# A change to a kernel

A Trainium2 kernel in Tile for eight cores. Each change is traced through the code before it is run; then its result is given, and at the end why.

## The inputs

From the reference program:

~~~python
kernel_name = 'mk_adj_preln_d4_adj_r2_abf3d5'
~~~

The reference program's inputs, by name, type and shape, before any split over the cores:

~~~text
x: bfloat16 [3327, 256]
adj: bfloat16 [3327, 3327]
L1_gnn_W_sa: bfloat16 [256, 256]
L1_gnn_a_sa: bfloat16 [1, 512]
L1_gnn_W_gcnb: bfloat16 [256, 256]
L1_gnn_b_gcnb: bfloat16 [256]
L1_gnn_Wa: bfloat16 [1, 512]
L1_gnn_ba: bfloat16 [1]
L1_gnn_Wb: bfloat16 [1, 512]
L1_gnn_bb: bfloat16 [1]
L2_gnn_Wq: bfloat16 [256, 256]
L2_gnn_bq: bfloat16 [256]
L2_gnn_Wk: bfloat16 [256, 256]
L2_gnn_bk: bfloat16 [256]
L2_gnn_Wv: bfloat16 [256, 256]
L2_gnn_bv: bfloat16 [256]
L3_gnn_W_stack: bfloat16 [2, 256, 512]
~~~

## The kernel

This version passes the check below. Parts that the changes do not touch are left out, as marked.

~~~python
from contextlib import contextmanager
import concourse.bass as bass
from concourse import mybir
F32 = mybir.dt.float32
BF = mybir.dt.bfloat16
ACT = mybir.ActivationFunctionType
ALU = mybir.AluOpType
AX = mybir.AxisListType
N = 3327
D = 256
OWN = 416
TW = [128, 128, 128, 32]
NJ = 26
EPS = 1e-5
GT = [[0, 1, 2, 3, 4, 5, 6], [8, 9, 10, 11, 12, 13, 14], [16, 17, 18, 19, 20, 21, 22], [7, 15, 23, 24, 25]]
SC = [(i * 512, 512) for i in range(6)] + [(3072, 255)]
# ... lines 17 to 27 stand in the diff
    def jts(self, c):
        return range(c * 8, c * 8 + 8) if c < 3 else range(24, 26)
    def ms(self):
        return self.psM.tile([128, 512], F32, name="m")
    def ss(self):
        return self.psS.tile([128, 512], F32, name="s")
    def msb(self):
        return self.psM.tile([128, 1024], BF, name="m")
    def setup(self):
        nc, sb, ins = self.nc, self.const, self.ins
# ... lines 38 to 41 left out
        self.ident = sb.tile([128, 128], BF, name="ident")
        nc.vector.tensor_scalar(self.ident[:], iota_r[:], iota_c[:, 0:1], None, ALU.is_equal)
        self.ident2 = sb.tile([128, 128], BF, name="ident2")
        nc.vector.tensor_scalar(self.ident2[:], iota_r[:], iota_c[:, 0:1], 2.0, ALU.is_equal, ALU.mult)
# ... lines 46 to 49 left out
        self.Gb = sb.tile([128, 32], BF, name="Gb")
# ... lines 51 to 56 left out
    def load_rows(self):
        nc, ins = self.nc, self.ins
        eng = nc.sync
        pid = eng.partition_id()
        r0 = eng.snap(pid * OWN)
        last = eng.snap((pid * 2911 + 2911) // 7)
        self.x16, self.adjr = [], []
        for t in range(4):
            self.x16.append(self.const.tile([128, D], BF, name=f"x16_{t}"))
# ... lines 66 to 70 left out
        eng.dma_start(out=self.x16[3][31:32, :], in_=ins["x"][bass.ds(last, 1), :])
# ... lines 72 to 78 left out
        nc, sb, ins = self.nc, self.const, self.ins
# ... lines 80 to 89 left out
        self.Wg = sb.tile([128, 2, 258], BF, name="Wg")
        q.dma_start(out=self.Wg[:, :, :256], in_=ins["L1_gnn_W_gcnb"][:, :].rearrange("(k p) e -> p k e", p=128))
        self.bab = sb.tile([128, 2], BF, name="bab")
        self.bg = sb.tile([128, 256], BF, name="bg")
# ... lines 94 to 98 left out
        self.Wk = nat("Wk", ins["L2_gnn_Wk"][:, :])
        self.Wv = nat("P", ins["L2_gnn_Wv"][:, :], self.Pp)
        q.dma_start(out=self.bv[:], in_=ins["L2_gnn_bv"][:].unsqueeze(0).broadcast_to([128, 256]))
        self.W1 = [nat(f"W3_{l}", ins["L3_gnn_W_stack"][l, :, :]) for l in range(2)]
    def tr(self, name, src, off):
        nc = self.nc
        ps = self.msb()
        o = self.work.tile([128, 2, 256], BF, name="PT", bufs=2) if name == "WsaT" else self.const.tile([128, 2, 256], BF, name=name)
        pv = ps[:, :512].rearrange("p (e d) -> p e d", e=2)
# ... lines 108 to 113 left out
    def prep_l1(self):
        nc, sb = self.nc, self.const
        pv = self.msb()
# ... lines 117 to 124 left out
        self.bqf = sb.tile([128, 2], F32, name="bqf")
        nc.vector.tensor_copy(self.bqf[:], vc[:, :, 6])
        WsaT = self.tr("WsaT", self.Wsa, 0)
        ps = self.ms()
        for kd in range(2):
            for ke in range(2):
                nc.tensor.matmul(ps[:, kd * 2:kd * 2 + 2], WsaT[:, ke, kd * 128:(kd + 1) * 128], av[:, ke, :],
                                 start=ke == 0, stop=ke == 1)
        wf = sb.tile([128, 2, 2], F32, name="wf")
        nc.vector.tensor_copy(wf[:], ps[:, 0:4].rearrange("p (k c) -> p k c", k=2))
        lo = sb.tile([128, 2, 2], F32, name="wlo")
        for c, s in ((0, 1), (2, 0)):
            nc.vector.tensor_copy(self.wv[:, :, c], wf[:, :, s])
            nc.vector.tensor_tensor(lo[:, :, s], wf[:, :, s], self.wv[:, :, c], ALU.subtract)
            nc.vector.tensor_copy(self.wv[:, :, c + 1], lo[:, :, s])
        self.wlr = sb.tile([128, 2, 2, 128], BF, name="wlr")
        for k in range(2):
            nc.vector.tensor_copy(self.wlr[:, k], self.wv[:, k, 2:4].unsqueeze(2).broadcast_to([128, 2, 128]))
    def prep_att(self):
        self.WqT = self.tr("WqT", self.Wq, 0)
        self.WvT = self.tr("WvT", self.Wv, 0)
        self.W2T = [self.tr(f"W2T_{l}", self.W1[l], 256) for l in range(2)]
    def ln_a(self, x, n):
        nc, w = self.nc, self.work
        st = w.tile([128, 6], F32, name="lnst")
        mv = w.tile([128, 2], F32, name="lnmv")
        nc.vector.bn_stats(st[:n], x)
        nc.vector.bn_aggr(mv[:n], st[:n])
        ve = w.tile([128, 1], F32, name="lnve")
        nc.vector.tensor_scalar(ve[:n], mv[:n, 1:2], EPS, None, ALU.add)
        rs = w.tile([128, 1], F32, name="lnrs")
        nc.gpsimd.tensor_tensor(rs[:n], ve[:n], self.pw[:n, 0:1], ALU.pow)
        xm = w.tile([128, D], F32, name="tm")
        nc.vector.tensor_scalar(xm[:n], x, mv[:n, 0:1], 0.0, ALU.subtract, ALU.max)
        return xm, rs
    def ln_b(self, xm, rs, out, n):
        self.nc.vector.tensor_scalar(out, xm[:n], rs[:n, 0:1], None, ALU.mult)
    def ln(self, x, out, n):
        xm, rs = self.ln_a(x, n)
        self.ln_b(xm, rs, out, n)
    @contextmanager
    def exchange(self, width, with_T):
        hg = [self.gat.tile([128, len(self.jts(c)), width], BF, name=f"hg_{c}") for c in range(4)]
        hTg = [self.gat.tile([128, 8, 2 * TW[c]], BF, name=f"hTg_{c}") for c in range(4)] if with_T else []
        outs = [g[:] for g in hg + hTg]
        with self.tc.collective(replica_groups=[list(range(8))], shared_outs=outs, sems=len(outs)) as cc:
            self.cc, self.nhg, self.nhTg = cc, hg, hTg
            yield
        self.hg, self.hTg = hg, hTg
    def send(self, t, h, hT=None):
        cc = self.cc
        if hT is not None:
            inc = cc.remote_dma_broadcast_einops(self.nhTg[t][:], hT, remote_sem=cc.sems[4 + t], repeat="R d f -> S d R f")
            cc.wait_inc(cc.sems[4 + t], inc, acquire=[self.nhTg[t][:]])
# ... lines 179 to 192 stand in the diff
        return self.hg[c][:, jt - c * 8, :]
    def layer0(self):
# ... lines 195 to 201 stand in the diff
            pend = []
            for t in range(5):
                if t < 4:
                    pend.append((t, self.ln_a(self.x16[t][:TW[t], :], TW[t])))
                if t:
                    u, (xm, rs) = pend.pop(0)
                    self.ln_b(xm, rs, hs[u][:TW[u], :256], TW[u])
                    self.send(u, hs[u][:TW[u], :])
    def layer0_adj(self):
        nc, w, tc = self.nc, self.work, self.tc
        self.adjT = self.const.tile([128, NJ, OWN], BF, name="adjT")
        self.maskT = self.big.tile([128, NJ, OWN], BF, name="maskT")
        self.x1 = [None] * 4
        self.tailc = [None] * 4
        for t in ORD:
            n = TW[t]
# ... lines 218 to 221 left out
            for c in ORD:
                jts = self.jts(c)
                ps = self.psT.tile([128, 8, 128], BF, name="pt")
                for ji, jt in enumerate(jts):
                    src = av[:, ji, c * 128:(c + 1) * 128] if c < 3 else tcol[:n, ji, :, :].rearrange("i r p -> i (r p)")
# ... lines 227 to 234 left out
    def tail_adj(self):
        nc = self.nc
        self.adjTt = self.const.tile([128, 7, 4, 32], BF, name="adjTt")
        pin = self.tc.keep_in_program_order
        pin(nc.gpsimd.memset(self.adjTt[:, 5:7, 3, :], 0.0))
        pin(nc.gpsimd.tensor_copy(self.adjTt[:, :, 0:3, :].rearrange("p u g i -> p g u i"),
                                  self.adjT[:, 0:24, 384:416].rearrange("p (g u) i -> p g u i", g=3)[:, :, 0:7, :]))
        pin(nc.gpsimd.tensor_copy(self.adjTt[:, 0:2, 3, :], self.adjT[:, 7:16:8, 384:416]))
        pin(nc.gpsimd.tensor_copy(self.adjTt[:, 2:5, 3, :], self.adjT[:, 23:26, 384:416]))
    def fold(self, dst_ps, parts, cols):
        for p, o in zip(parts, dst_ps):
            self.nc.tensor.matmul(o[:32, :cols], self.G[:], p[:, :cols], start=True, stop=True)
    def tail_mm(self, m, width):
        nc = self.nc
        ps = self.ms()
        for i, jt in enumerate(JORD):
            g = i % 4
            nc.tensor.matmul(ps[32 * g:32 * g + 32, :width], m[:, jt, 384:416], self.jslice(jt)[:, :width],
                             start=i < 4, stop=i >= NJ - 4, skip_group_check=True)
        return ps
    def layer0_rows(self):
        nc, w = self.nc, self.work
        self.SLb = self.big.tile([128, OWN], F32, name="SLb")
        self.sm = [None] * 4
        for t in ORD:
# ... lines 260 to 266 left out
            else:
                parts = []
                for i, m in enumerate((self.maskT, self.adjT)):
                    pp = self.tail_mm(m, 257)
                    sp = w.tile([128, 257], F32, name=("part0", "Pt")[i], bufs=1)
# ... lines 272 to 277 left out
                self.fold((psm, psa), parts, 257)
            mk = self.maskT[:, :, t * 128:t * 128 + n]
# ... lines 280 to 285 left out
            nc.vector.reciprocal(rn[:n], nrm[:n])
            tm = w.tile([128, 257], F32, name="tm")
            nc.scalar.activation(tm[:n], psm[:n, 0:257], ACT.Copy, scale=rn[:n, 0:1])
            nc.vector.tensor_tensor(tm[:n], tm[:n], psa[:n, 0:257], ALU.add)
            rd = w.tile([128, 1], F32, name="rd")
            nc.vector.reciprocal(rd[:n], tm[:n, 256:257])
            x1 = self.keep.tile([128, D], F32, name=f"xa_{t}")
            nc.vector.scalar_tensor_tensor(x1[:n], tm[:n, :256], rd[:n, 0:1], self.x16[t][:n, :], ALU.mult, ALU.add)
            self.x1[t] = x1
            self.publish1(t)
            nc.vector.tensor_scalar(mk, mk, 0.5, BIG, ALU.is_lt, ALU.mult)
# ... lines 297 to 303 stand in the diff
        ps = self.ms()
        for k in range(2):
            nc.tensor.matmul(ps[:n, 0:6], hT[:, k, :], self.wv[:, k, :], start=k == 0, stop=k == 1)
        s = self.keep.tile([128, 6], F32, name=f"sm_{t}")
        nc.vector.tensor_copy(s[:n], ps[:n, 0:6])
        nc.vector.tensor_tensor(s[:n, 0:1], s[:n, 0:1], s[:n, 1:2], ALU.add)
# ... lines 310 to 315 stand in the diff
        for k in range(2):
            for c in range(2):
                nc.tensor.matmul(ps[:, :n], self.wlr[:, k, c, :], hT[:, k, :], start=i == 0, stop=i == 3)
                i += 1
# ... lines 320 to 328 stand in the diff
            nc.vector.tensor_tensor(sr[:, :nj], self.hg[c][:, :, 258], self.hg[c][:, :, 259], ALU.add)
            srm = w.tile([128, 8], F32, name="srm")
            nc.vector.tensor_scalar(srm[:, :nj], sr[:, :nj], -0.01, None, ALU.mult)
            for ji, jt in enumerate(jts):
# ... lines 333 to 496 stand in the diff
        return hTg[c][:, :, k * 32:(k + 1) * 32].rearrange("d r (q p) -> d q r p", q=2)
    def arhs(self, t, c, r0, r1):
# ... lines 499 to 506 stand in the diff
        banks = [self.ss(), self.ss()]
        nc.vector.memset(banks[1][96:128, 127:384], -1e30)
# ... lines 509 to 536 stand in the diff
            nc.vector.tensor_reduce(nmb[:, b:b + 1], banks[b][:, :W2[b]], AX.X, ALU.max, negate=True)
        nm = w.tile([128, 1], F32, name="nmt")
        nc.vector.tensor_tensor(nm[:], nmb[:, 0:1], nmb[:, 1:2], ALU.min)
        P = w.tile([128, 896], BF, name="Pt", bufs=1)
        ss = w.tile([128, 2], F32, name="sst")
# ... lines 542 to 553 stand in the diff
        nc.vector.tensor_copy(nM[:], pm2[:, 0:1])
        cf = w.tile([128, 1], F32, name="cft")
        nc.scalar.activation(cf[:], nm[:], ACT.Exp, scale=-1.0, bias=nM[:, 0:1])
        C = w.tile([128, 32], BF, name="Ct")
        nc.vector.tensor_scalar(C[:], self.Gb[:], cf[:, 0:1], None, ALU.mult)
        s2 = w.tile([128, 2], BF, name="s2t")
        sf = w.tile([128, 1], F32, name="sft")
# ... lines 561 to 574 stand in the diff
                if u < len(GT[g]):
                    jt = GT[g][u]
                    nc.tensor.matmul(po[32 * g:32 * g + 32, :256], PT[:, u, 32 * g:32 * g + 32],
                                     hg[jt // 8][:, jt % 8, :256], start=u == 0, stop=u == len(GT[g]) - 1,
# ... lines 579 to 584 stand in the diff
        nc.tensor.matmul(pc[:32, 64:66], C[:], s2[:], start=True, stop=True)
        rinv = w.tile([128, 1], F32, name="rinv")
        nc.vector.tensor_reduce(rinv[:32], pc[:32, 64:66], AX.X, ALU.add)
# ... lines 588 to 600 stand in the diff
        q = w.tile([128, 2, 128], BF, name="q1")
        for e in range(2):
# ... lines 603 to 666 stand in the diff
             tc.sbuf_pool(name="gat", bufs=2) as self.gat, tc.sbuf_pool(name="big", bufs=1) as self.big, \
             tc.sbuf_pool(name="work", bufs=2) as self.work, tc.sbuf_pool(name="Pp", bufs=2) as self.Pp, \
             tc.psum_pool(name="psS", bufs=3) as self.psS, tc.psum_pool(name="psT", bufs=2) as self.psT, \
             tc.psum_pool(name="psM", bufs=3) as self.psM:
            with tc.manual_schedule(engines={ET.SP, ET.Pool, ET.DVE, ET.PE}):
                self.load_rows()
                self.setup()
                self.load_weights()
                self.layer0()
# ... lines 676 to 683 stand in the diff
~~~

## The check

Each version is built for the chip and then run in the instruction-level simulator with its race detector on. The run must end, and the outputs must be finite and agree with the reference within bounds. A version can fail by a data race, a semaphore race, a deadlock, NaN or inf, wrong values, a read of memory that it has not written, or a refusal by the build. The simulator fills memory that was never written with NaN and refuses most reads of bytes that still belong to an earlier tile. Tile gives a tile its slot at its first write; tiles of one tag take their slots in the order in which the code first writes them, while other ready work may be reordered; a deadlock over slots is found when the kernel is built.

## Change 1, to the kernel above

~~~diff
--- before.py
+++ after.py
@@ -17,11 +17,36 @@
 HW = 260
 ORD = [0, 1, 3, 2]
 JORD = [j for c in ORD for j in (range(c * 8, c * 8 + 8) if c < 3 else range(24, 26))]
-PORD = [0, 1, 2, 3, 6, 4, 5]
+P1, P2 = [0, 1, 2, 3, 6], [4, 5]
+PORD = P1 + P2
 BIG = 1e9
 ET = mybir.EngineType
 def input_shard_spec():
     return {}
+def weave(*items):
+    ev = []
+    for g, it in enumerate(items):
+        gen, n = it[0], it[1]
+        lo, hi = it[2:] if len(it) > 2 else (0.0, 1.0)
+        ev += [(lo + (hi - lo) * (k + 0.5) / n, g) for k in range(n)]
+    for _, g in sorted(ev):
+        next(items[g][0], None)
+    for it in items:
+        for _ in it[0]:
+            pass
+def stagger(gens):
+    live, started = list(gens), 0
+    while live:
+        started = min(started + 1, len(live))
+        done = []
+        for g in live[:started]:
+            try:
+                next(g)
+            except StopIteration:
+                done.append(g)
+        for g in done:
+            live.remove(g)
+        started -= len(done)
 class K:
     def __init__(self, tc, ins, out):
         self.tc, self.nc, self.ins, self.out = tc, tc.nc, ins, out
@@ -179,14 +204,14 @@
         pat = dict(repeat="R p f -> S p R f") if t < 3 else dict(repeat="R (q p) f -> S (R p) q f", sizes={"p": 16})
         inc = cc.remote_dma_broadcast_einops(self.nhg[t][:], h, remote_sem=cc.sems[t], **pat)
         cc.wait_inc(cc.sems[t], inc, acquire=[self.nhg[t][:]])
-    def transpose_own(self, src, n, name):
+    def transpose_own(self, src, n, name, eng=None):
         nc = self.nc
         ps = self.msb()
         o = self.keep.tile([128, 2, n], BF, name=name, bufs=2 if name.startswith("hT") else 1)
         pv = ps[:, :2 * n].rearrange("p (k i) -> p k i", k=2)
         for k in range(2):
             nc.tensor.transpose(pv[:, k, :], src[:n, k * 128:(k + 1) * 128], self.ident[:n, :n])
-        nc.vector.tensor_copy(o[:], pv)
+        self.cp(eng or nc.vector, o[:], pv)
         return o
     def jslice(self, jt):
         c = jt // 8
@@ -195,7 +220,7 @@
         nc, w, tc = self.nc, self.work, self.tc
         hs = []
         for t in range(4):
-            h = w.tile([128, HW], BF, name=f"h0_{t}", bufs=1)
+            h = w.tile([128, HW], BF, name=f"hr_{t}", bufs=1)
             nc.vector.memset(h[:, 256:260], 1.0)
             hs.append(h)
         with self.exchange(HW, False):
@@ -297,7 +322,7 @@
     def publish1(self, t):
         nc, w = self.nc, self.work
         n = TW[t]
-        h = w.tile([128, HW], BF, name=f"h1_{t}", bufs=1)
+        h = w.tile([128, HW], BF, name=f"hr_{t}", bufs=1)
         nc.vector.memset(h[:, 256:258], 1.0)
         self.ln(self.x1[t][:n], h[:n, :256], n)
         hT = self.transpose_own(h, n, f"hT_{t}")
@@ -310,6 +335,7 @@
         nc.vector.tensor_copy(h[:n, 258:259], s[:n, 0:1])
         nc.vector.tensor_tensor(h[:n, 259:260], s[:n, 0:1], h[:n, 258:259], ALU.subtract)
         self.send(t, h[:n, :])
+        nc.vector.tensor_tensor(s[:n, 4:6], s[:n, 4:6], self.bab[:n], ALU.add)
         self.sm[t] = s
         ps = self.ms()
         i = 0
@@ -320,9 +346,40 @@
         nc.scalar.copy(self.SLb[:, t * 128:t * 128 + n], ps[:, :n])
     def layer1(self):
         nc, w = self.nc, self.work
-        SLb, sm = self.SLb, self.sm
-        eT = self.maskT
-        for c in ORD:
+        SLb, sm, eT = self.SLb, self.sm, self.maskT
+        gates = [None] * 4
+        slx = []
+        for t in range(4):
+            n = TW[t]
+            sl = self.keep.tile([128, 1], F32, name=f"sl_{t}")
+            nc.vector.tensor_tensor(sl[:n], sm[t][:n, 2:3], sm[t][:n, 3:4], ALU.add)
+            nc.vector.tensor_scalar(sl[:n], sl[:n], 0.01, 80.0, ALU.mult, ALU.min)
+            slx.append(sl)
+        pa, pb = (self.psT.tile([128, 512], F32, name="pt") for _ in range(2))
+        acc = [pa[:, 0:256], pa[:, 256:512], pb[:, 0:256]]
+        at = self.ms()
+        pe = [self.ss() for _ in range(3)]
+        et = self.ms()
+        def tail(ps, m, c, width):
+            for i, jt in enumerate(JORD):
+                if jt // 8 != c:
+                    continue
+                g = i % 4
+                nc.tensor.matmul(ps[32 * g:32 * g + 32, :width], m[:, jt, 384:416], self.jslice(jt)[:, :width],
+                                 start=i < 4, stop=i >= NJ - 4, skip_group_check=True)
+        def adj_h(c):
+            for t in range(3):
+                for jt in self.jts(c):
+                    nc.tensor.matmul(acc[t], self.adjT[:, jt, t * 128:t * 128 + 128], self.jslice(jt)[:, :256],
+                                     start=(jt == JORD[0] and t != 1), stop=jt == JORD[-1], skip_group_check=True)
+            tail(at, self.adjT, c, 256)
+        def e_h(c, t):
+            if t == 3:
+                return tail(et, eT, c, 257)
+            for jt in self.jts(c):
+                nc.tensor.matmul(pe[t][:, :257], eT[:, jt, t * 128:t * 128 + 128], self.jslice(jt)[:, :257],
+                                 start=jt == JORD[0], stop=jt == JORD[-1])
+        def e_calc(c):
             jts = self.jts(c)
             nj = len(jts)
             sr = w.tile([128, 8], F32, name="sr")
@@ -333,164 +390,195 @@
                 z = w.tile([128, OWN], F32, name="PT", bufs=2)
                 nc.vector.scalar_tensor_tensor(z[:], SLb[:], sr[:, ji:ji + 1], eT[:, jt, :], ALU.add, ALU.max)
                 nc.scalar.activation(eT[:, jt, :], z[:], ACT.Exp, scale=-0.99, bias=srm[:, ji:ji + 1])
-        pa, pb = (self.psT.tile([128, 512], F32, name="pt") for _ in range(2))
-        acc = [pa[:, 0:256], pa[:, 256:512], pb[:, 0:256]]
-        for c in ORD:
-            for t in range(3):
-                for jt in self.jts(c):
-                    nc.tensor.matmul(acc[t], self.adjT[:, jt, t * 128:t * 128 + 128], self.jslice(jt)[:, :256],
-                                     start=(jt == JORD[0] and t != 1), stop=jt == JORD[-1], skip_group_check=True)
-        tsb = []
-        for t in range(3):
-            o = self.keep.tile([128, 256], BF, name=f"tsb_{t}")
-            nc.scalar.copy(o[:], acc[t])
-            tsb.append(o)
-        pp = self.tail_mm(self.adjT, 256)
-        o = self.keep.tile([128, 256], BF, name="tsb_3")
-        nc.scalar.copy(o[:], pp[:, :256])
-        tsb.append(o)
-        self.pe = [self.ss() for _ in range(3)]
-        for c in ORD:
-            for t in range(3):
-                for jt in self.jts(c):
-                    nc.tensor.matmul(self.pe[t][:, :257], eT[:, jt, t * 128:t * 128 + 128], self.jslice(jt)[:, :257],
-                                     start=jt == JORD[0], stop=jt == JORD[-1])
-        at, gb = [], []
-        for t in range(4):
+                yield
+        def gate_a():
+            self.tsT = []
+            tsb = []
+            for t in range(4):
+                o = self.keep.tile([128, 256], BF, name=f"tsb_{t}")
+                nc.scalar.copy(o[:], acc[t] if t < 3 else at[:, :256])
+                tsb.append(o)
+            yield
+            for t in range(4):
+                if t < 3:
+                    self.tsT.append(self.transpose_own(tsb[t], 128, f"tsT_{t}"))
+                else:
+                    pp = self.ms()
+                    o = self.keep.tile([128, 2, 32], BF, name="tsT_3")
+                    for k in range(2):
+                        nc.tensor.matmul(pp[:, k * 32:k * 32 + 32], tsb[3][:, k * 128:(k + 1) * 128], self.Gb[:], start=True, stop=True)
+                    nc.vector.tensor_copy(o[:], pp[:, :64].rearrange("p (k i) -> p k i", k=2))
+                    self.tsT.append(o)
+                yield
+        def gate_b(t):
             n = TW[t]
-            if t < 3:
-                tsT = self.transpose_own(tsb[t], n, f"tsT_{t}")
-            else:
-                pp = self.ms()
-                tsT = self.keep.tile([128, 2, 32], BF, name="tsT_3")
-                for k in range(2):
-                    nc.tensor.matmul(pp[:, k * 32:k * 32 + 32], tsb[3][:, k * 128:(k + 1) * 128], self.Gb[:], start=True, stop=True)
-                nc.vector.tensor_copy(tsT[:], pp[:, :64].rearrange("p (k i) -> p k i", k=2))
             pb = self.ms()
             for k in range(2):
-                nc.tensor.matmul(pb[:n, :258], tsT[:, k, :], self.Wg[:, k, :], start=k == 0, stop=k == 1)
+                nc.tensor.matmul(pb[:n, :258], self.tsT[t][:, k, :], self.Wg[:, k, :], start=k == 0, stop=k == 1)
             z2 = w.tile([128, 2], F32, name="z2")
             nc.vector.tensor_tensor(z2[:n], pb[:n, 256:258], sm[t][:n, 4:6], ALU.add)
-            nc.vector.tensor_tensor(z2[:n], z2[:n], self.bab[:n], ALU.add)
+            nc.scalar.activation(z2[:n], z2[:n], ACT.Tanh, scale=0.5)
             a = self.keep.tile([128, 2], F32, name=f"att_{t}")
-            nc.scalar.activation(z2[:n], z2[:n], ACT.Tanh, scale=0.5)
-            nc.vector.tensor_scalar(a[:n], z2[:n], 0.5, 0.5, ALU.mult, ALU.add)
+            nc.gpsimd.tensor_scalar(a[:n], z2[:n], 0.5, 0.5, ALU.mult, ALU.add)
             g = self.keep.tile([128, 256], F32, name=f"gb_{t}")
-            nc.vector.tensor_tensor(g[:n], pb[:n, :256], self.bg[:n], ALU.add)
-            nc.vector.tensor_scalar(g[:n], g[:n], a[:n, 1:2], None, ALU.mult)
-            at.append(a)
-            gb.append(g)
+            nc.gpsimd.tensor_scalar(g[:n], self.bg[:n], a[:n, 1:2], 0.0, ALU.mult, ALU.add)
+            nc.vector.scalar_tensor_tensor(g[:n], pb[:n, :256], a[:n, 1:2], g[:n], ALU.mult, ALU.add)
             x1h = self.x1[t]
             nc.gpsimd.tensor_scalar(x1h[:n], x1h[:n], 1.0, 0.5, ALU.mult, ALU.add)
+            gates[t] = (a, g)
+        for c in ORD:
+            adj_h(c)
+        for t in range(4):
+            nc.scalar.activation(slx[t][:TW[t]], slx[t][:TW[t]], ACT.Exp)
+        ec = {c: e_calc(c) for c in ORD}
+        for _ in ec[0]:
+            pass
+        for t in range(4):
+            e_h(0, t)
+        for _ in range(4):
+            next(ec[1])
+        ga = gate_a()
+        next(ga)
+        for _ in ec[1]:
+            next(ga, None)
+        for _ in ga:
+            pass
+        for t in range(4):
+            e_h(1, t)
+        for _ in ec[3]:
+            pass
+        for t in range(2):
+            next(ec[2])
+        gate_b(0)
+        gate_b(1)
+        for t in range(4):
+            e_h(3, t)
+        for t in range(3):
+            next(ec[2])
+        gate_b(3)
+        gate_b(2)
+        for _ in ec[2]:
+            pass
         self.x2 = [None] * 4
-        self.at, self.gb = at, gb
-        self.prep_att()
-        self.tail_adj()
-        with self.exchange(D, True):
-            self.layer1_rows()
-    def layer1_rows(self):
-        nc, w = self.nc, self.work
-        sm, at, gb, eT = self.sm, self.at, self.gb, self.maskT
-        for t in ORD:
+        def rows(t):
             n = TW[t]
+            a, gb = gates[t]
+            e_h(2, t)
             if t < 3:
-                pe = self.pe[t]
+                p = pe[t]
             else:
-                pp = self.tail_mm(eT, 257)
                 sp = w.tile([128, 257], F32, name="part0", bufs=1)
-                nc.vector.tensor_copy(sp[:], pp[:, :257])
-                pe = self.ms()
-                self.fold((pe,), (sp,), 257)
-            sl = w.tile([128, 1], F32, name="sl")
-            nc.vector.tensor_tensor(sl[:n], sm[t][:n, 2:3], sm[t][:n, 3:4], ALU.add)
-            nc.vector.tensor_scalar(sl[:n], sl[:n], 0.01, 80.0, ALU.mult, ALU.min)
-            nc.scalar.activation(sl[:n], sl[:n], ACT.Exp)
+                nc.vector.tensor_copy(sp[:], et[:, :257])
+                yield
+                p = self.ms()
+                self.fold((p,), (sp,), 257)
             rden = w.tile([128, 1], F32, name="rden")
-            nc.vector.scalar_tensor_tensor(rden[:n], sl[:n], 1e-5, pe[:n, 256:257], ALU.mult, ALU.add)
+            nc.vector.scalar_tensor_tensor(rden[:n], slx[t][:n], 1e-5, p[:n, 256:257], ALU.mult, ALU.add)
             nc.vector.reciprocal(rden[:n], rden[:n])
-            nc.vector.tensor_tensor(rden[:n], rden[:n], at[t][:n, 0:1], ALU.mult)
+            nc.vector.tensor_tensor(rden[:n], rden[:n], a[:n, 0:1], ALU.mult)
             xi = w.tile([128, 256], BF, name="xi")
-            nc.scalar.activation(xi[:n], pe[:n, :256], ACT.Copy, scale=rden[:n, 0:1])
+            nc.scalar.activation(xi[:n], p[:n, :256], ACT.Copy, scale=rden[:n, 0:1])
+            yield
             xiT = self.transpose_own(xi, n, f"tsT_{t}")
+            yield
             px = self.ms()
             for k in range(2):
                 nc.tensor.matmul(px[:n, :256], xiT[:, k, :], self.Wsa[:, k, :], start=k == 0, stop=k == 1)
-            pre = w.tile([128, 256], F32, name="tm")
-            nc.vector.tensor_tensor(pre[:n], px[:n, :256], gb[t][:n], ALU.add)
-            nc.scalar.activation(pre[:n], pre[:n], ACT.Tanh, scale=0.5)
+            nc.vector.tensor_tensor(gb[:n], px[:n, :256], gb[:n], ALU.add)
+            nc.scalar.activation(gb[:n], gb[:n], ACT.Tanh, scale=0.5)
+            yield
             x2 = self.keep.tile([128, D], F32, name=f"xb_{t}")
-            nc.vector.scalar_tensor_tensor(x2[:n], pre[:n], 0.5, self.x1[t][:n], ALU.mult, ALU.add)
+            nc.vector.scalar_tensor_tensor(x2[:n], gb[:n], 0.5, self.x1[t][:n], ALU.mult, ALU.add)
             self.x2[t] = x2
-            self.publish_att(t, x2, "a", self.WqT, self.Wk, self.bqf, 1.0 / 16.0)
+            yield from self.publish_att(t, x2, "a", self.WqT, self.Wk, self.bqf, 1.0 / 16.0, nc.scalar)
             nc.gpsimd.tensor_tensor(x2[:n], x2[:n], self.bv[:n], ALU.add)
-    def publish_att(self, t, x, tag, Wa, Wb, bias, scale):
+        with self.exchange(D, True):
+            stagger([rows(t) for t in ORD])
+    def publish_att(self, t, x, tag, Wa, Wb, bias, scale, eng):
         n = TW[t]
         if t == 0:
             self.h, self.qp = [None] * 4, [None] * 4
         if tag is not None:
             h = self.keep.tile([128, D], BF, name=f"h{tag}_{t}")
-            self.ln(x[:n], h[:n, :], n)
+            xm, rs = self.ln_a(x[:n], n)
+            yield
+            self.ln_b(xm, rs, h[:n, :], n)
         else:
             h = x
-        hT = self.transpose_own(h, n, f"hT_{t}")
+        yield
+        hT = self.transpose_own(h, n, f"hT_{t}", eng)
         self.send(t, h[:n, :], hT[:].rearrange("p k i -> p (k i)"))
         self.h[t] = h
-        self.qp[t] = self.q_two(t, hT, Wa, Wb, bias, scale)
-    def attention(self, mode, finish):
-        nc, w = self.nc, self.work
-        hg, hTg, qp = self.hg, self.hTg, self.qp
-        for t in ORD:
-            if t == 3:
-                finish(3, *self.attention_tail(mode, hg, hTg, qp[3]))
-                continue
-            P = self.Pp.tile([128, N + 1], BF, name="P")
-            nm = w.tile([128, 7], F32, name="nm")
-            ss = w.tile([128, 7], F32, name="ss")
-            nc.gpsimd.memset(P[:, N:N + 1], 0.0)
-            for i in PORD:
-                c0, wd = SC[i]
-                ps = self.ss()
-                c, hf = i // 2, i % 2
-                o = ps[:] if c < 3 else ps[:, :256]
+        yield
+        yield from self.q_two(t, hT, Wa, Wb, bias, scale, eng)
+    def A(self, t, pieces):
+        nc, w, L = self.nc, self.work, self.L
+        T = L["t"][t]
+        if not T:
+            T["P"] = self.Pp.tile([128, N + 1], BF, name="P")
+            T["nm"] = w.tile([128, 7], F32, name="nm")
+            T["ss"] = w.tile([128, 7], F32, name="ss")
+            nc.gpsimd.memset(T["P"][:, N:N + 1], 0.0)
+        P, nm, ss = T["P"], T["nm"], T["ss"]
+        for i in pieces:
+            c0, wd = SC[i]
+            ps = self.ss()
+            c, hf = i // 2, i % 2
+            o = ps[:] if c < 3 else ps[:, :256]
+            for k in range(2):
+                nc.tensor.matmul(o, L["qp"][t][:, k, :], self.krhs(L["hTg"], c, hf * 4, hf * 4 + 4, k),
+                                 start=k == 0, stop=(k == 1 and L["mode"] == "mul"))
+            if L["mode"] == "add":
+                nc.tensor.matmul(o, self.ident2[:], self.arhs(t, c, hf * 4, hf * 4 + 4), start=False, stop=True)
+            nc.vector.tensor_reduce(nm[:, i:i + 1], ps[:, :wd], AX.X, ALU.max, negate=True)
+            nc.scalar.activation(P[:, c0:c0 + wd], ps[:, :wd], ACT.Exp, bias=nm[:, i:i + 1],
+                                 accum_out=ss[:, i:i + 1])
+            yield
+    def B(self, t):
+        nc, w, L = self.nc, self.work, self.L
+        T = L["t"][t]
+        P, nm, ss, mode, hg = T["P"], T["nm"], T["ss"], L["mode"], L["hg"]
+        nM = w.tile([128, 1], F32, name="nM")
+        nc.vector.tensor_reduce(nM[:], nm[:], AX.X, ALU.min)
+        cf = w.tile([128, 7], F32, name="cf")
+        nc.scalar.activation(cf[:], nm[:], ACT.Exp, scale=-1.0, bias=nM[:, 0:1])
+        for k, i in enumerate(PORD):
+            c0, wd = SC[i]
+            eng = nc.vector if k < 3 else nc.gpsimd
+            eng.tensor_scalar(P[:, c0:c0 + wd], P[:, c0:c0 + wd], cf[:, i:i + 1], 1.0, ALU.mult, ALU.mult)
+        sc = w.tile([128, 7], F32, name="sc")
+        nc.vector.tensor_tensor(sc[:], cf[:], ss[:], ALU.mult)
+        rinv = w.tile([128, 1], F32, name="rinv")
+        nc.vector.tensor_reduce(rinv[:], sc[:], AX.X, ALU.add)
+        nc.vector.reciprocal(rinv[:], rinv[:])
+        yield
+        po = self.ms()
+        def pv(c, PT):
+            for ji, jt in enumerate(self.jts(c)):
                 for k in range(2):
-                    nc.tensor.matmul(o, qp[t][:, k, :], self.krhs(hTg, c, hf * 4, hf * 4 + 4, k),
-                                     start=k == 0, stop=(k == 1 and mode == "mul"))
-                if mode == "add":
-                    nc.tensor.matmul(o, self.ident2[:], self.arhs(t, c, hf * 4, hf * 4 + 4), start=False, stop=True)
-                nc.vector.tensor_reduce(nm[:, i:i + 1], ps[:, :wd], AX.X, ALU.max, negate=True)
-                nc.scalar.activation(P[:, c0:c0 + wd], ps[:, :wd], ACT.Exp, bias=nm[:, i:i + 1],
-                                     accum_out=ss[:, i:i + 1])
-            nM = w.tile([128, 1], F32, name="nM")
-            nc.vector.tensor_reduce(nM[:], nm[:], AX.X, ALU.min)
-            cf = w.tile([128, 7], F32, name="cf")
-            nc.scalar.activation(cf[:], nm[:], ACT.Exp, scale=-1.0, bias=nM[:, 0:1])
-            for i, (c0, wd) in enumerate(SC):
-                eng = nc.vector if i < 4 else nc.gpsimd
-                eng.tensor_scalar(P[:, c0:c0 + wd], P[:, c0:c0 + wd], cf[:, i:i + 1], 1.0, ALU.mult, ALU.mult)
-            sc = w.tile([128, 7], F32, name="sc")
-            nc.vector.tensor_tensor(sc[:], cf[:], ss[:], ALU.mult)
-            rinv = w.tile([128, 1], F32, name="rinv")
-            nc.vector.tensor_reduce(rinv[:], sc[:], AX.X, ALU.add)
-            nc.vector.reciprocal(rinv[:], rinv[:])
-            po = self.ms()
-            for c in ORD:
-                jts = self.jts(c)
-                nj = len(jts)
-                pt = self.psT.tile([128, 8, 128], BF, name="pt")
-                for ji, jt in enumerate(jts):
-                    nc.tensor.transpose(pt[:, ji, :], P[:, jt * 128:(jt + 1) * 128], self.ident[:])
-                PT = w.tile([128, 8, 128], BF, name="PT", bufs=2)
-                if mode == "mul":
-                    nc.vector.tensor_tensor(PT[:, :nj], pt[:, :nj], self.adjT[:, jts[0]:jts[-1] + 1, t * 128:t * 128 + 128], ALU.mult)
-                else:
-                    nc.scalar.copy(PT[:, :nj], pt[:, :nj])
-                for ji, jt in enumerate(jts):
-                    for k in range(2):
-                        nc.tensor.matmul(po[:, k * 128:k * 128 + 128], hg[c][:, ji, k * 128:(k + 1) * 128], PT[:, ji, :],
-                                         start=(jt == JORD[0] and k == 0), stop=jt == JORD[-1], skip_group_check=True)
-            OT = w.tile([128, 2, 128], BF, name="OT")
-            nc.scalar.copy(OT[:], po[:, :256].rearrange("p (k i) -> p k i", k=2))
-            finish(t, OT, rinv)
+                    nc.tensor.matmul(po[:, k * 128:k * 128 + 128], hg[c][:, ji, k * 128:(k + 1) * 128], PT[:, ji, :],
+                                     start=(jt == JORD[0] and k == 0), stop=jt == JORD[-1], skip_group_check=True)
+        prev = None
+        for c in ORD:
+            jts = self.jts(c)
+            nj = len(jts)
+            pt = self.psT.tile([128, 8, 128], BF, name="pt")
+            for ji, jt in enumerate(jts):
+                nc.tensor.transpose(pt[:, ji, :], P[:, jt * 128:(jt + 1) * 128], self.ident[:])
+            PT = w.tile([128, 8, 128], BF, name="PT", bufs=2)
+            if mode == "mul":
+                nc.vector.tensor_tensor(PT[:, :nj], pt[:, :nj], self.adjT[:, jts[0]:jts[-1] + 1, t * 128:t * 128 + 128], ALU.mult)
+            else:
+                nc.scalar.copy(PT[:, :nj], pt[:, :nj])
+            yield
+            if prev:
+                pv(*prev)
+                yield
+            prev = (c, PT)
+        pv(*prev)
+        OT = w.tile([128, 2, 128], BF, name="OT")
+        nc.scalar.copy(OT[:], po[:, :256].rearrange("p (k i) -> p k i", k=2))
+        T["O"] = OT, rinv
     def krhs(self, hTg, c, r0, r1, k):
         if c < 3:
             return hTg[c][:, r0:r1, k * 128:(k + 1) * 128]
@@ -499,8 +587,9 @@
         if c < 3:
             return self.adjr[t][:].rearrange("i (r x) -> i r x", r=8)[:, r0:r1, c * 128:(c + 1) * 128]
         return self.tailc[t][:].rearrange("i q r p -> i (q r p)")
-    def attention_tail(self, mode, hg, hTg, q):
-        nc, w = self.nc, self.work
+    def A3(self):
+        nc, w, L = self.nc, self.work, self.L
+        T, hTg, q, mode = L["t"][3], L["hTg"], L["qp"][3], L["mode"]
         h3t = w.tile([128, 2, 128], BF, name="h3t", bufs=1)
         for k in range(2):
             nc.gpsimd.tensor_copy(h3t[:, k, :].rearrange("d (r p) -> d r p", r=8), hTg[3][:, :, k * 32 + 16:k * 32 + 32])
@@ -509,28 +598,30 @@
         runs = [(0, 0, g, g, 0, 4) for g in range(3)] + [(0, 128 * c, 3, c, 7, 8) for c in range(3)] + \
                [(0, 384, 3, 3, 0, 1)] + [(1, 0, g, g, 4, 7) for g in range(3)] + [(1, 0, 3, 3, 1, 2)]
         first = {}
-        for k in range(3 if mode == "add" else 2):
-            for b, col, g, c, r0, r1 in runs:
-                wd = 128 * (r1 - r0)
-                if b == 1 and c == 3:
-                    wd = 127
-                if k < 2:
-                    lhsT = q[:, k, :]
-                    rhs = self.krhs(hTg, c, r0, r1, k)
-                else:
-                    lhsT = self.ident2[:32, :32]
-                    rhs = self.arhs(3, c, r0, r1)[:32]
-                if c == 3:
+        for half in ([r for r in runs if r[3] != 2], [r for r in runs if r[3] == 2]):
+            for k in range(3 if mode == "add" else 2):
+                for b, col, g, c, r0, r1 in half:
+                    wd = 128 * (r1 - r0)
+                    if b == 1 and c == 3:
+                        wd = 127
                     if k < 2:
-                        rhs = hTg[3][:, :, k * 32 + 16 * r0:k * 32 + 16 * r0 + 16]
-                        if wd == 127:
-                            rhs = h3t[:, k, :127]
+                        lhsT = q[:, k, :]
+                        rhs = self.krhs(hTg, c, r0, r1, k)
                     else:
-                        rhs = rhs[:, r0 * 128:r0 * 128 + wd]
-                st = (b, g) not in first
-                first[(b, g)] = 1
-                nc.tensor.matmul(banks[b][32 * g:32 * g + 32, col:col + wd], lhsT, rhs, start=st,
-                                 stop=k == (2 if mode == "add" else 1), skip_group_check=True)
+                        lhsT = self.ident2[:32, :32]
+                        rhs = self.arhs(3, c, r0, r1)[:32]
+                    if c == 3:
+                        if k < 2:
+                            rhs = hTg[3][:, :, k * 32 + 16 * r0:k * 32 + 16 * r0 + 16]
+                            if wd == 127:
+                                rhs = h3t[:, k, :127]
+                        else:
+                            rhs = rhs[:, r0 * 128:r0 * 128 + wd]
+                    st = (b, g) not in first
+                    first[(b, g)] = 1
+                    nc.tensor.matmul(banks[b][32 * g:32 * g + 32, col:col + wd], lhsT, rhs, start=st,
+                                     stop=k == (2 if mode == "add" else 1), skip_group_check=True)
+                yield
         W2 = (512, 384)
         nmb = w.tile([128, 2], F32, name="nmb")
         for b in range(2):
@@ -542,12 +633,27 @@
         for b in range(2):
             nc.scalar.activation(P[:, b * 512:b * 512 + W2[b]], banks[b][:, :W2[b]], ACT.Exp, bias=nm[:, 0:1],
                                  accum_out=ss[:, b:b + 1])
+        T["P"], T["nm"], T["ss"] = P, nm, ss
+    def B3(self):
+        nc, w, L = self.nc, self.work, self.L
+        T, hg, mode = L["t"][3], L["hg"], L["mode"]
+        P, nm, ss = T["P"], T["nm"], T["ss"]
         pm = self.ms()
         nc.tensor.transpose(pm[0:1, :128], nm[:, 0:1], self.identF[:])
         mrow = w.tile([1, 32], F32, name="mrow")
         nc.vector.tensor_reduce(mrow[:], pm[0:1, :128].rearrange("o (g i) -> o i g", g=4), AX.X, ALU.min)
         mrep = w.tile([1, 4, 32], F32, name="mrep")
         nc.vector.tensor_copy(mrep[:], mrow[:].unsqueeze(1).broadcast_to([1, 4, 32]))
+        yield
+        pt = self.psT.tile([128, 8, 128], BF, name="pt")
+        for u in range(7):
+            nc.tensor.transpose(pt[:, u, :], P[:, u * 128:(u + 1) * 128], self.ident[:])
+        PT = w.tile([128, 8, 128], BF, name="PT3", bufs=1)
+        if mode == "mul":
+            nc.vector.tensor_tensor(PT[:, :7], pt[:, :7], self.adjTt[:].rearrange("p u g i -> p u (g i)"), ALU.mult)
+        else:
+            nc.scalar.copy(PT[:, :7], pt[:, :7])
+        yield
         pm2 = self.ms()
         nc.tensor.matmul(pm2[:, 0:1], mrep[:].rearrange("o g i -> o (g i)"), self.one[:], start=True, stop=True)
         nM = w.tile([128, 1], F32, name="nMt")
@@ -561,14 +667,7 @@
         nc.vector.tensor_tensor(sf[:], ss[:, 0:1], ss[:, 1:2], ALU.add)
         nc.vector.tensor_copy(s2[:, 0:1], sf[:])
         nc.vector.tensor_tensor(s2[:, 1:2], sf[:], s2[:, 0:1], ALU.subtract)
-        pt = self.psT.tile([128, 8, 128], BF, name="pt")
-        for u in range(7):
-            nc.tensor.transpose(pt[:, u, :], P[:, u * 128:(u + 1) * 128], self.ident[:])
-        PT = w.tile([128, 8, 128], BF, name="PT", bufs=2)
-        if mode == "mul":
-            nc.vector.tensor_tensor(PT[:, :7], pt[:, :7], self.adjTt[:].rearrange("p u g i -> p u (g i)"), ALU.mult)
-        else:
-            nc.scalar.copy(PT[:, :7], pt[:, :7])
+        yield
         po = self.ms()
         for u in range(7):
             for g in range(4):
@@ -579,6 +678,7 @@
                                      skip_group_check=True)
         op = w.tile([128, 256], BF, name="opt")
         nc.scalar.copy(op[:], po[:, :256])
+        yield
         pc = self.ms()
         for k in range(2):
             nc.tensor.matmul(pc[:, k * 32:k * 32 + 32], op[:, k * 128:(k + 1) * 128], C[:], start=True, stop=True)
@@ -588,13 +688,13 @@
         nc.vector.reciprocal(rinv[:32], rinv[:32])
         OT = w.tile([128, 2, 128], BF, name="OT")
         nc.scalar.copy(OT[:, :, :32], pc[:, :64].rearrange("p (k i) -> p k i", k=2))
-        return OT, rinv
+        T["O"] = OT, rinv
     def proj(self, OT, n, W):
         py = self.ms()
         for k in range(2):
             self.nc.tensor.matmul(py[:n, :256], OT[:, k, :n], W[:, k, 0:256], start=k == 0, stop=k == 1)
         return py
-    def q_two(self, t, hT, Wa, Wb, bias, scale):
+    def q_two(self, t, hT, Wa, Wb, bias, scale, eng):
         nc, w = self.nc, self.work
         n = TW[t]
         p1 = self.ms()
@@ -603,64 +703,83 @@
             for k in range(2):
                 nc.tensor.matmul(p1[:, e * 128:e * 128 + n], Wa[:, k, e * 128:(e + 1) * 128], hT[:, k, :],
                                  start=k == 0, stop=k == 1)
-        for e in range(2):
-            if bias is None:
-                nc.scalar.copy(q[:, e, :n], p1[:, e * 128:e * 128 + n])
-            else:
+        if bias is None:
+            self.cp(eng, q[:, :, :n], p1[:, :256].rearrange("p (k i) -> p k i", k=2)[:, :, :n])
+        else:
+            for e in range(2):
                 nc.scalar.activation(q[:, e, :n], p1[:, e * 128:e * 128 + n], ACT.Identity, bias=bias[:, e:e + 1])
+        yield
         p2 = self.ms()
         qp = self.keep.tile([128, 2, n], BF, name=f"qp_{t}", bufs=2)
         for e in range(2):
             for k in range(2):
                 nc.tensor.matmul(p2[:, e * 128:e * 128 + n], Wb[:, k, e * 128:(e + 1) * 128], q[:, k, :n],
                                  start=k == 0, stop=k == 1)
-        nc.vector.tensor_scalar(qp[:], p2[:, :256].rearrange("p (k i) -> p k i", k=2)[:, :, :n], scale, None, ALU.mult)
-        return qp
-    def layer2(self):
-        nc, w = self.nc, self.work
-        self.x3 = [None] * 4
-        def finish(t, OT, rinv):
-            n = TW[t]
-            py = self.proj(OT, n, self.WvT)
-            x3 = self.keep.tile([128, D], F32, name=f"xa_{t}")
-            nc.vector.scalar_tensor_tensor(x3[:n], py[:n, :256], rinv[:n, 0:1], self.x2[t][:n], ALU.mult, ALU.add)
-            self.x3[t] = x3
-            self.publish_att(t, x3, "b", self.W1[0], self.W2T[0], None, 1.0)
-        with self.exchange(D, True):
-            self.attention("add", finish)
-    def layer3(self):
-        nc, w = self.nc, self.work
-        hb = self.h
-        def finish_a(t, OT, rinv):
-            n = TW[t]
-            py = self.proj(OT, n, self.W1[0])
-            y = w.tile([128, D], F32, name="tm")
-            nc.vector.scalar_tensor_tensor(y[:n], py[:n, :256], rinv[:n, 0:1], hb[t][:n, :], ALU.mult, ALU.add)
-            o = self.keep.tile([128, D], BF, name=f"ha_{t}")
-            nc.vector.scalar_tensor_tensor(o[:n], y[:n], 0.01, y[:n], ALU.mult, ALU.max)
-            self.publish_att(t, o, None, self.W1[1], self.W2T[1], None, 1.0)
-        with self.exchange(D, True):
-            self.attention("mul", finish_a)
-        hx = self.h
-        gl = [self.gat.tile([128, 8, D], BF, name=f"hg_{t}") if t < 3 else self.gat.tile([128, 8, D], BF, name="hTg_0") for t in range(4)]
-        def finish_b(t, OT, rinv):
-            n = TW[t]
-            py = self.proj(OT, n, self.W1[1])
-            y = w.tile([128, D], F32, name="tm")
-            nc.vector.scalar_tensor_tensor(y[:n], py[:n, :256], rinv[:n, 0:1], hx[t][:n, :], ALU.mult, ALU.add)
-            nc.vector.scalar_tensor_tensor(y[:n], y[:n], 0.01, y[:n], ALU.mult, ALU.max)
-            o = self.keep.tile([128, D], BF, name=f"fin_{t}")
-            nc.vector.tensor_tensor(o[:n], y[:n], self.x3[t][:n], ALU.add)
-            cc = self.cc
-            inc = cc.remote_dma_broadcast_einops(gl[t][:n], o[:n, :], remote_sem=cc.sems[t], repeat="R p f -> S p R f")
-            cc.wait_inc(cc.sems[t], inc, acquire=[gl[t][:n]])
-            out = self.out
-            eng = nc.sync
-            m = n if t < 3 else 31
-            eng.dma_start(out=out[0:7 * OWN, :].rearrange("(r x) d -> x r d", r=7)[t * 128:t * 128 + n], in_=gl[t][:n, 0:7, :])
-            eng.dma_start(out=out[7 * OWN + t * 128:7 * OWN + t * 128 + m, :], in_=gl[t][:m, 7, :])
-        with self.tc.collective(replica_groups=[list(range(8))], shared_outs=[g[:] for g in gl], sems=4) as self.cc:
-            self.attention("mul", finish_b)
+        pv = p2[:, :256].rearrange("p (k i) -> p k i", k=2)[:, :, :n]
+        if eng is nc.scalar:
+            nc.scalar.activation(qp[:], pv, ACT.Copy, scale=scale)
+        else:
+            nc.vector.tensor_scalar(qp[:], pv, scale, None, ALU.mult)
+        self.qp[t] = qp
+        yield
+    def cp(self, eng, out, in_):
+        if eng is self.nc.scalar:
+            eng.copy(out, in_)
+        else:
+            eng.tensor_copy(out, in_)
+    def F2(self, t, L):
+        nc, n = self.nc, TW[t]
+        OT, rinv = L["t"][t]["O"]
+        py = self.proj(OT, n, self.WvT)
+        x3 = self.keep.tile([128, D], F32, name=f"xa_{t}")
+        nc.vector.scalar_tensor_tensor(x3[:n], py[:n, :256], rinv[:n, 0:1], self.x2[t][:n], ALU.mult, ALU.add)
+        self.x3[t] = x3
+        yield
+        yield from self.publish_att(t, x3, "b", self.W1[0], self.W2T[0], None, 1.0, nc.vector)
+    def gat_out(self, t, L, W, h, o):
+        nc, n = self.nc, TW[t]
+        OT, rinv = L["t"][t]["O"]
+        py = self.proj(OT, n, W)
+        y = self.work.tile([128, D], F32, name="tm")
+        nc.vector.scalar_tensor_tensor(y[:n], py[:n, :256], rinv[:n, 0:1], h[:n, :], ALU.mult, ALU.add)
+        nc.vector.scalar_tensor_tensor(o[:n], y[:n], 0.01, y[:n], ALU.mult, ALU.max)
+    def F3a(self, t, L):
+        o = self.keep.tile([128, D], BF, name=f"ha_{t}")
+        self.gat_out(t, L, self.W1[0], self.hb[t], o)
+        yield
+        yield from self.publish_att(t, o, None, self.W1[1], self.W2T[1], None, 1.0, self.nc.scalar)
+    def F3b(self, t, L):
+        nc, n = self.nc, TW[t]
+        y = self.work.tile([128, D], F32, name="fy")
+        self.gat_out(t, L, self.W1[1], self.hx[t], y)
+        o = self.keep.tile([128, D], BF, name=f"fin_{t}")
+        nc.vector.tensor_tensor(o[:n], y[:n], self.x3[t][:n], ALU.add)
+        cc, g = self.cc, self.gl[t]
+        inc = cc.remote_dma_broadcast_einops(g[:n], o[:n, :], remote_sem=cc.sems[t], repeat="R p f -> S p R f")
+        cc.wait_inc(cc.sems[t], inc, acquire=[g[:n]])
+        out = self.out
+        m = n if t < 3 else 31
+        nc.sync.dma_start(out=out[0:7 * OWN, :].rearrange("(r x) d -> x r d", r=7)[t * 128:t * 128 + n], in_=g[:n, 0:7, :])
+        nc.sync.dma_start(out=out[7 * OWN + t * 128:7 * OWN + t * 128 + m, :], in_=g[:m, 7, :])
+        yield
+    def attention(self, F, nf, exchange, nxt):
+        L = self.L
+        for _ in self.A(0, P2):
+            pass
+        weave((self.A(1, P2), 2, 0, 0.3), (self.B(0), 8), (self.A3(), 5, 0.3, 1))
+        with exchange:
+            weave((self.A(2, PORD), 7), (self.B(1), 8), (F(0, L), nf), (self.B3(), 5))
+            weave((self.B(2), 8), (F(1, L), nf), (F(3, L), nf, 0.1, 1.1))
+            f2 = F(2, L)
+            if not nxt:
+                for _ in f2:
+                    pass
+                return
+            weave((f2, nf), (self.begin(nxt), 10))
+    def begin(self, mode):
+        self.L = dict(mode=mode, hg=self.nhg, hTg=self.nhTg, qp=self.qp, t=[{} for _ in range(4)])
+        for t in (0, 1):
+            yield from self.A(t, P1)
     def run(self):
         tc = self.tc
         with tc.sbuf_pool(name="const", bufs=1) as self.const, tc.sbuf_pool(name="keep", bufs=1) as self.keep, \
@@ -676,8 +795,23 @@
                 self.layer0_adj()
             with self.exchange(HW, False):
                 self.layer0_rows()
-            self.layer1()
-            self.layer2()
-            self.layer3()
+            self.prep_att()
+            self.tail_adj()
+            with tc.manual_schedule(engines={ET.PE, ET.Activation, ET.DVE, ET.Pool}):
+                self.layer1()
+                self.nhg, self.nhTg = self.hg, self.hTg
+                for _ in self.begin("add"):
+                    pass
+                self.x3 = [None] * 4
+                self.attention(self.F2, 7, self.exchange(D, True), "mul")
+                self.hb = self.h
+                self.attention(self.F3a, 5, self.exchange(D, True), "mul")
+                self.hx = self.h
+                self.attention(self.F3b, 1, self.final_exchange(), None)
+    @contextmanager
+    def final_exchange(self):
+        self.gl = [self.gat.tile([128, 8, D], BF, name=f"hg_{t}" if t < 3 else "hTg_0") for t in range(4)]
+        with self.tc.collective(replica_groups=[list(range(8))], shared_outs=[g[:] for g in self.gl], sems=4) as self.cc:
+            yield
 def kernel(tc, ins, outs):
     K(tc, ins, outs[0]).run()
~~~

### Trace

1. The diff, in order.
- `P1`, `P2`, and the helpers `weave` and `stagger`, which interleave generators at emission time.
- `transpose_own` takes an engine for its PSUM copy.
- Layer 0 `h0_t` and layer 1 `h1_t` both become tag `hr_t`, bufs 1, in `work`.
- `publish1` adds `bab` into `s[:, 4:6]`.
- `layer1` is rewritten: `pa`, `pb` (psT), `at`, `et` (psM), `pe` (all three psS banks), generators `e_calc`, `gate_a`, `rows` and a plain function `gate_b`.
- `publish_att` becomes a generator that yields between `ln_a` and `ln_b`.
- `attention` splits into `A`, `B`, `A3`, `B3` over a dictionary `L`, holding `P`, `nm`, `ss` and `O = OT, rinv` between phases.
- The tail's `PT` becomes `PT3`, bufs 1.
- `q_two` becomes a generator; `cp`, `F2`, `F3a`, `F3b`, `begin` and `final_exchange` are new.
- `run` moves `prep_att` and `tail_adj` forward and puts the later layers under `tc.manual_schedule(engines={ET.PE, ET.Activation, ET.DVE, ET.Pool})`.

2. `hr_t`: layer 0 writes it and sends it; `publish1(t)` writes the second tile of the tag. Does the second wait for the first? With bufs 1 its first write, `nc.vector.memset(h[:, 256:258], 1.0)`, needs the first tile's release, and the send is that tile's last reader, emitted long before. It closes.

3. PSUM in `layer1`. `pa`, `pb` take both psT slots until the copies in `gate_a`. `at` is first written in `adj_h(0)`, `et` in `e_h(0, 3)`, leaving one psM slot until `gate_a` copies `at`. Each other `ms()` there (`pp`, `pb`, `px`, `p1`, `p2`, `p`) is written and read inside one segment, so one free slot is enough. `et` is copied to `part0` before row 3 asks for `p`.
   Accumulation: `acc[0]` and `acc[1]` share a bank; only t = 0 carries `start`. The Trainium skill's PSUM page says a start clears the whole bank's bits on its quadrants, so the unstarted `acc[1]` overwrites first. JORD runs chunks 0, 1, 3, 2, and `e_h` is called in that order, with chunk 2 in `rows`. Each of the four quadrants of `et` starts at i < 4. No fault.

4. Work tags in `stagger`. Generators start a round apart: t = 0, 1, 3, 2. Row 3 has one extra yield, so rows 3 and 2 step together. `xi`, `tm`, `lnrs` and `q1` are each held over a yield, at most two at once: rows 3 and 2 both write, then both read in the next round. Bufs 2 covers it.

5. `qp` and `hg` captured early. `begin` stores `qp=self.qp`; `publish_att` at t = 0 makes a new list, so the old `L` keeps the old one. `begin(nxt)` runs inside the next exchange with `self.nhg`, after F(0), F(1), F(3) have sent chunks 0, 1, 3; P1 = [0, 1, 2, 3, 6] needs just those. `wait_inc(..., acquire=...)` precedes these reads in emission. `gat` has 2 slots, and exchange n+2 is entered after layer n's last reader. These close.

6. PSUM in `attention`. `A3` holds two psS banks over yields and `A(1, P2)` uses one at a time: at most 3 of 3. `B` holds `po` (one psM) over its yields; F and B3 use one psM tile per segment. psT tiles are written and copied in one segment. Enough slots.

7. `PT` in `B`: PT of chunk 0, then of chunk 1, then `pv` of chunk 0, then PT of chunk 3 on the first slot. Two slots suffice; `PT3` no longer takes part.

8. Values kept from `B` to `F`. `T["O"] = OT, rinv` is read first by `F(t)`. How many of each are live? `work` has bufs=2, and `name="OT"` and `name="rinv"` are used both in `B` and in `B3`.
   `OT` is written at the end of `B`, in the ninth `next`. `weave` gives B eight events, so it comes in the leftover loop. Weave 2 emits F(0)'s read of OT0 early, then OT3 (B3, at 0.9), then OT1 in the leftovers. Weave 3 emits F(1)'s and F(3)'s reads before OT2 in the leftovers. At most two are live.

9. `rinv` is different: in `B` it is written in the first segment, before the first `yield`: `rinv = w.tile([128, 1], F32, name="rinv")`, then `nc.vector.tensor_reduce(rinv[:], sc[:], AX.X, ALU.add)`.
   Weave 1: B(0) writes rinv0 (slot 0).
   Weave 2: B(1)'s first event is at 0.5/8 = 0.0625 and writes rinv1 (slot 1). F(0) with nf = 7 starts at 0.0714 and reads rinv0, freeing slot 0. B3's fifth event, at 0.9, writes rinv3 (`nc.vector.tensor_reduce(rinv[:32], pc[:32, 64:66], ...)`) in slot 0. At the end rinv1 and rinv3 are both live, as F(1) and F(3) have not run.
   Weave 3: `weave((self.B(2), 8), (F(1, L), nf), (F(3, L), nf, 0.1, 1.1))`. Events sort as B(2) at 0.0625, F(1) at 0.5/7 = 0.0714, F(3) at 0.1714. B(2)'s first segment is therefore emitted first and asks for a third `rinv`.

10. Can any slot free before it? rinv1's last reader is F(1)'s `nc.vector.scalar_tensor_tensor(x3[:n], py[:n, :256], rinv[:n, 0:1], ...)` with t = 1; rinv3's is the same line with t = 3. Both are on DVE and emitted after B(2)'s `tensor_reduce` on DVE. DVE is among the engines of the manual schedule, so its instructions keep program order. The write waits for a release that stands behind it on its own queue. Could the scheduler move F(1) ahead? The manual schedule forbids that for DVE. Later layers repeat it: nf = 5 puts F(1) at 0.1, nf = 1 at 0.5, both after 0.0625.

11. Does the old code have the same count? There `finish(t, OT, rinv)` followed each tile immediately, so one `rinv` was live. The new hold over phases causes it.

12. Other places, briefly. `nm` and `ss`: t0' and t1' of the next layer reuse slots whose `B` is already emitted. `P` tag: `Wv` is read in `prep_att` before. `gpsimd.tensor_scalar` in `gate_b` touches SBUF only; `pb` goes through DVE. Space grows by roughly 2 KiB for `PT3`, 2 KiB for `fy` and a little for `sl_t`, less about 2 KiB for the merged `h`; the total cannot be formed.

13. Weighing: the third `rinv` in weave 3 is certain on any order the manual schedule allows, and slots are settled at build. Nothing else found fails earlier. The forecast is a slot deadlock on tag `rinv`, found when the kernel is built, in the first `attention` call.

Verdict before the run: it deadlocks (chance of passing: 6 in 100).

### Result

The version deadlocked.

~~~text
concourse.bass_interp.DeadlockException: Deadlock detected!
Tile rinv_2091 (needed by I-2092, InstTensorReduce from kernel.py::552) is waiting for a slot of tag 'rinv' (without tag= or offset=, a tile's tag is its name) of pool 'work' (bufs=2); all of that tag's slots are held by rinv_1829, rinv_2045.
If the tiles on a line above must be live at the same time, raise bufs= for their tag or give some of them another tag.
Core 0, ins I-2093, InstReciprocal from kernel.py::553 deadlocked waiting for instruction I-2092, InstTensorReduce from kernel.py::552 to complete in instruction I-2093
Core 0, ins I-2098, InstTensorScalarPtr from kernel.py::735 deadlocked waiting for instruction I-2093, InstReciprocal from kernel.py::553 to start in instruction I-2098
Core 0, ins I-2103, InstTensorScalarPtr from kernel.py::735 deadlocked waiting for instruction I-2098, InstTensorScalarPtr from kernel.py::735 to start in instruction I-2103
Core 0, ins I-2119, InstBNStats from kernel.py::176 deadlocked waiting for instruction I-2098, InstTensorScalarPtr from kernel.py::735 to complete in instruction I-2119
Core 0, ins I-2119, InstBNStats from kernel.py::176 deadlocked waiting for instruction I-2103, InstTensorScalarPtr from kernel.py::735 to start in instruction I-2119
Core 0, ins I-2120, InstBNStatsAggregate from kernel.py::177 deadlocked waiting for instruction I-2119, InstBNStats from kernel.py::176 to complete in instruction I-2120
Core 0, ins I-2122, InstTensorScalarPtr from kernel.py::179 deadlocked waiting for instruction I-2120, InstBNStatsAggregate from kernel.py::177 to complete in instruction I-2122
Core 0, ins I-2124, InstTensorTensor from kernel.py::181 deadlocked waiting for instruction I-2122, InstTensorScalarPtr from kernel.py::179 to complete in instruction I-2124
Core 0, ins I-2126, InstTensorScalarPtr from kernel.py::183 deadlocked waiting for instruction I-2120, InstBNStatsAggregate from kernel.py::177 to complete in instruction I-2126
[cut]
~~~

## Trying a fix

Steps 9 and 10 found it: rinv_1829 is B(1)'s tile, rinv_2045 is B3's, and rinv_2091, first written by I-2092, is B(2)'s. A separate one-slot tag for B3 leaves at most two of B's tiles live and changes no emission order.

~~~diff
--- before.py
+++ after.py
@@ -684,5 +684,5 @@
             nc.tensor.matmul(pc[:, k * 32:k * 32 + 32], op[:, k * 128:(k + 1) * 128], C[:], start=True, stop=True)
         nc.tensor.matmul(pc[:32, 64:66], C[:], s2[:], start=True, stop=True)
-        rinv = w.tile([128, 1], F32, name="rinv")
+        rinv = w.tile([128, 1], F32, name="rinvt", bufs=1)
         nc.vector.tensor_reduce(rinv[:32], pc[:32, 64:66], AX.X, ALU.add)
         nc.vector.reciprocal(rinv[:32], rinv[:32])
~~~

F(0) reads rinv0 in weave 2, so B(2) takes its slot beside rinv1. F(3) reads the lone rinvt before the next layer's B3 writes it. OT, nm, ss and P recount to two live at most, PT likewise. The cost is one slot of four bytes per partition before padding. A hidden fault in the later layers, a race or a value error, remains the main risk; passing is likely. Chance of passing: 80 in 100.

The patched version passed the check.

The run confirms that one `rinvt` slot for `B3`, beside two `rinv` slots for `B`, clears the deadlock, and that no race or value error shows in the simulator; the patched version was not run on a chip. The patch cures the fault. It gives up no overlap and no part of the change, only a little `work` space. The code shows no other place to mend.

## Why change 1 failed

The deciding rule: a tile of a full tag waits until an earlier one is released, and a release that stands behind the waiting write on the same engine cannot come when the manual schedule keeps that engine in program order. The old code called `finish` right after each tile, so one `rinv` was live and its reader was always emitted before the next tile was asked for.

On a chip. The build stops while the instructions are being ordered, so no program exists and nothing reaches a chip.

The trace in hindsight. The forecast was right. Steps 9 and 10 decided it: `rinv` is written before the first `yield`, B(2) at 0.0625 comes before F(1) at 0.0714, and DVE order is fixed. An `InstBNStats` follows the blocked reads, which only `F2` leads to, so the first `attention` call is the one, as step 13 said.

Step 8 holds too: `B` has eight yields, so `OT` comes in the ninth `next`, and at most two are live. The patched version passes with the `OT` slots unchanged.

Step 12 left the space total unformed. The failing version stopped on slots. The patched version fits, with one small slot more.

To carry over. When a tile's producer and consumer are split into generators that are woven together under a fixed engine order, list, at each emission, the tiles of each tag that are written and whose last use, read or write, has not yet been emitted. Compare that count with `bufs`, counting every function that shares the tag name.
